# A change to a kernel

A Trainium2 kernel in Tile. Each change is traced through the code before it is run; then its result is given, and at the end why.

## The inputs

From the reference program:

~~~python
kernel_name = 'mk_adj_preln_d4_adj_256_d86bb6'
~~~

The reference program's inputs, by name, type and shape:

~~~text
x: float32 [128, 64, 256]
adj: float32 [64, 64]
L0_gnn_W1: float32 [512, 256]
L0_gnn_b1: float32 [512]
L0_gnn_g1: float32 [512]
L0_gnn_be1: float32 [512]
L0_gnn_W2: float32 [256, 512]
L0_gnn_b2: float32 [256]
L0_gnn_g2: float32 [256]
L0_gnn_be2: float32 [256]
L1_gnn_Wg0: float32 [256, 256]
L1_gnn_bg0: float32 [256]
L1_gnn_Wg1: float32 [256, 256]
L1_gnn_bg1: float32 [256]
L1_gnn_Wih: float32 [4, 1024, 256]
L1_gnn_Whh: float32 [4, 1024, 256]
L1_gnn_bih: float32 [4, 1024]
L1_gnn_bhh: float32 [4, 1024]
L2_gnn_Wqkv: float32 [256, 768]
L2_gnn_Wo: float32 [256, 256]
L3_gnn_W: float32 [256, 768]
~~~

## The kernel

This version passes the check below. Parts that the changes do not touch are left out, as marked.

~~~python
from contextlib import ExitStack
import concourse.bass as bass
import concourse.tile as tile
from concourse import mybir
from concourse.masks import make_identity
from concourse._compat import with_exitstack
F32 = mybir.dt.float32
AF = mybir.ActivationFunctionType
OP = mybir.AluOpType
AX = mybir.AxisListType
P = 128
EPS = 1e-5
# ... lines 13 to 36 left out
):
    nc = tc.nc
    B, T, D = x.shape
    H0 = w1t.shape[1]
    KD = D // P
# ... lines 42 to 44 left out
    SKIP = wih_t.shape[0]
    HEADS = 4
    HD = D // HEADS
    CH = 512
    NJ = CH // P
    NB = CH // T
    NCH = B * T // CH
    SUP = 2
    Q = P // 32
# ... lines 54 to 59 left out
    def pool(name, bufs, side="left"):
        stack = ExitStack()
        return stack.enter_context(tc.tile_pool(name=name, bufs=bufs, side=side,
# ... lines 63 to 78 left out
        nc.gpsimd.tensor_scalar(dst, src, eps, None, op0=OP.add)
# ... lines 80 to 117 left out
        ps = bank(f"idle_{name}")
        for i in range(n):
            nc.tensor.transpose(ps[:, :P], ident, ident)
    def ln_stats(src, name, tiles=range(NJ)):
# ... lines 122 to 141 left out
    def ln_apply(dst, src, mv, rstd, name, tiles=range(NJ), by_pool=False):
# ... lines 143 to 183 left out
    def to_tokens(src, name):
        banks = [bank(f"at{h}_{name}") for h in range(NJ // 2)]
        for j in range(NJ):
            for k in range(KD):
                f = j % 2 * D + k * P
                nc.tensor.transpose(banks[j // 2][:, f : f + P], src(k, j), ident)
        return banks
    dram = ctx.enter_context(tc.tile_pool(name="dram", bufs=4, space=bass.MemoryType.DRAM))
    def put(mid, name, tag="far", bufs=12):
        far = dram.tile([P, Q, CH * KD // Q], F32, tag=tag, name=f"far_{name}", bufs=bufs)
        nc.sync.dma_start(far, mid)
        return far
    def get(dst, far):
        src = far.rearrange("(a t) b n -> b t a n", a=Q)
        for b in range(Q):
            nc.sync.dma_start(dst[b * 32 : (b + 1) * 32], src[b])
    def reorder(dst, far, pairs):
        for i in range(2):
            for e in range(2):
                q = 2 * i + e if pairs else 2 * e + i
                v = far.rearrange("(x y n) (z r) d -> x y n z (r d)", x=2, y=2, r=2)
# ... lines 205 to 214 left out
    def add_squares(dst, base, src):
        for h in range(2):
            q = slice(h * Q // 2, (h + 1) * Q // 2)
            def part(a):
                return a.rearrange("p j (k q c) -> p q (j k) c", k=KD, q=Q)[:, q]
            nc.vector.tensor_add(part(dst), part(base), src[:, q].rearrange("p q (n c) -> p q n c", c=32))
    def bn_steps(stats, bn, pool, name, biased):
        n = stats.shape[1]
        mv = pool.tile([P, n, 2], F32, name=f"mv_{name}")
        sc = pool.tile([P, n], F32, name=f"sc_{name}")
        sh = pool.tile([P, n], F32, name=f"sh_{name}")
        for m in range(n):
            one = slice(m, m + 1)
            nc.vector.bn_aggr(mv[:, m, :], stats[:, m, :, :].rearrange("p c s -> p (c s)"))
            rsqrt(sc[:, one], mv[:, m, 1:2], EPS)
# ... lines 230 to 232 left out
            nc.vector.tensor_mul(sc[:, one], sc[:, one], bn[:, 1, one])
            nc.vector.tensor_mul(sh[:, one], mv[:, m, 0:1], sc[:, one])
            nc.vector.tensor_sub(sh[:, one], bn[:, 2, one], sh[:, one])
            if not biased:
                nc.vector.scalar_tensor_tensor(sh[:, one], bn[:, 0, one], sc[:, one], sh[:, one],
                                               op0=OP.mult, op1=OP.add)
            yield sc, sh
    def differences(engine, dst, b11, b12, b21, b22, third=None):
        t1, t2, t3, t4 = dst
        return [lambda: engine.tensor_tensor(t1, b12, b11, OP.subtract),
                lambda: ((third or engine).tensor_tensor(t3, b22, b12, OP.subtract),
                         engine.tensor_tensor(t2, b22, t1, OP.subtract)),
                lambda: engine.tensor_tensor(t4, b21, t2, OP.subtract)]
    GATES = (0, 2, 3, 1)
    wfar = {}
    st2 = const.tile([P, KD, NCH, 6], F32, name="st2")
# ... lines 249 to 256 left out
    st1 = w0.tile([P, KH, NCH, 6], F32, name="st1")
# ... lines 258 to 260 left out
    def load0(c):
        if c < NCH:
            xts[c] = l0.tile([P, NJ, D], F32, tag="xt", name=f"xt_{c}", bufs=3)
            nc.sync.dma_start(xts[c], xr[c])
    def moments0(c):
        return ln_moments(xts[c], f"a{c}", range(NJ)) if c < NCH else iter(())
    def shift0(c, late):
        for mv, rstd in late:
            nmr = small.tile([P, NJ], F32, tag=f"ln_nmr{NJ}", name=f"nmr_a{c}")
            nc.gpsimd.tensor_tensor(nmr, mv[:, :, 0], rstd, OP.mult)
            nc.gpsimd.tensor_scalar(nmr, nmr, -1.0, None, op0=OP.mult)
            shifts[c] = rstd, nmr
    def apply0(c, *tiles):
        if c >= NCH:
# ... lines 275 to 281 left out
    def aggregate0(c, by_both=True):
        aggs[c] = l0.tile([P, KD, CH], F32, tag="agg", name=f"agg_{c}")
        dst = aggs[c].rearrange("p k (j e t) -> p e (k j) t", e=2, t=T)
        for e, ps in enumerate(aggregate(hs.pop(c), ahat_t, f"a{c}")):
# ... lines 286 to 298 left out
        ps = bank(f"z1_{c}_{m}")
# ... lines 300 to 303 left out
    class Seven1:
        def __init__(self, c):
            self.c, self.banks = c, {}
            agg = aggs.pop(c)
# ... lines 308 to 326 left out
        def part(self, m, j):
# ... lines 328 to 330 left out
        def copy(self, m, j, tag):
            nc.scalar.copy(self.part(m, j), self.ps(tag))
        def add(self, m, j, tag):
            nc.vector.tensor_add(self.part(m, j), self.part(m, j), self.ps(tag))
        def c11(self):
            nc.gpsimd.tensor_tensor(self.part(0, 0), self.part(0, 0),
                                    self.z.rearrange("p (i n) -> p i n", i=2), OP.add)
# ... lines 338 to 353 left out
    class Seven2:
        def __init__(self, c):
            self.c, self.banks = c, {}
            self.b = {(k, j): a[:, :, halves2[j]] for k, a in enumerate(z1whole[c]) for j in range(2)}
# ... lines 358 to 381 left out
        def part(self, m, j):
            return z2[self.c][:, m, halves2[j]]
        def copy(self, m, j, tag):
            nc.scalar.copy(self.part(m, j), self.banks[tag])
        def add(self, m, j, tag):
            nc.vector.tensor_add(self.part(m, j), self.part(m, j), self.banks[tag])
        def stats(self, m):
            nc.vector.bn_stats(st2[:, m, self.c, :], z2[self.c][:, m, :])
    with tc.manual_schedule(engines={mybir.EngineType.PE, mybir.EngineType.DVE,
# ... lines 391 to 396 left out
        for c in range(2):
            xts[c] = l0.tile([P, NJ, D], F32, tag="xt", name=f"xt_{c}", bufs=3)
# ... lines 399 to 406 left out
        nc.vector.tensor_scalar(others, ident, -1.0, 1.0, op0=OP.mult, op1=OP.add)
# ... lines 408 to 412 left out
        next(late)
# ... lines 414 to 417 left out
        next(late)
        stats.append(next(late))
        ln_apply(hs[0], xts[0], *stats[0], "a00", parts[0])
        nc.vector.tensor_scalar(ahat_t, pt[:, :P], dinv, None, op0=OP.mult)
# ... lines 422 to 430 left out
        agg = aggs.pop(0)
# ... lines 432 to 440 left out
    with tc.manual_schedule(engines={mybir.EngineType.PE}):
# ... lines 442 to 445 left out
        w2_sb = l0b.tile([P, KH, D], F32, name="w2_sb", bufs=1)
        nc.gpsimd.dma_start(w2_sb, w2t.rearrange("(k p) f -> p k f", p=P))
        w1_sums = l0.tile([P, 4, D], F32, name="w1_sums", bufs=1)
        w2_sums = l0b.tile([P, 4, KH // 2, P], F32, name="w2_sums", bufs=1)
    tc.no_sync_barrier()
    def sums_of(dst, a):
        return [lambda d=d, u=u, v=v, op=op: nc.gpsimd.tensor_tensor(dst[:, d], u, v, op)
                for d, u, v, op in ((0, a[:, 0, 1], a[:, 1, 1], OP.add),
                                    (1, dst[:, 0], a[:, 0, 0], OP.subtract),
                                    (2, a[:, 0, 0], a[:, 0, 1], OP.subtract),
                                    (3, a[:, 1, 0], dst[:, 1], OP.subtract))]
    with tc.manual_schedule(engines={mybir.EngineType.PE, mybir.EngineType.DVE,
# ... lines 458 to 462 left out
        for _ in range(NJ):
            next(late)
# ... lines 465 to 468 left out
        next(late)
        sevens = {2: Seven1(2)}
        new_z1(1)
        agg = aggs.pop(1)
        load0(5)
        for m in range(KH):
            block1(1, m, agg)
            if m < NJ - 1:
                next(late)
# ... lines 478 to 484 left out
        for c in range(2, NCH - 1):
# ... lines 486 to 489 left out
            b = sevens[c + 1] = Seven1(c + 1) if c + 1 < NCH - 1 else None
# ... lines 491 to 493 left out
            next(late, None)
            next(late, None)
            if z:
                z.product(7, "X")
                z.add(1, 1, "X")
# ... lines 499 to 510 left out
            next(late, None)
            next(late, None)
# ... lines 513 to 517 left out
            if c > 6 and more:
                more.pop(0)()
# ... lines 520 to 525 left out
            a.add(0, 1, "Y")
        c = NCH - 1
        new_z1(c)
        agg = aggs.pop(c)
        for m in range(KH):
            if not m:
                a.product(7, "X")
                a.add(1, 1, "X")
# ... lines 534 to 542 left out
            else:
                sc1, sh1 = next(steps1)
# ... lines 545 to 549 left out
            next(steps1)
        sc1, sh1 = next(steps1)
# ... lines 552 to 554 left out
    with tc.manual_schedule(engines={mybir.EngineType.PE}):
        banks = product2([0, 1], True)
        close_l0()
        stage, close_stage = pool("stage", 1)
        wqkv_sb = stage.tile([P, KD, 3 * D], F32, name="wqkv_sb")
        wo_sb = stage.tile([P, KD, D], F32, name="wo_sb")
        bg0_sb = stage.tile([P, D], F32, name="bg0_sb")
        bg1_sb = const.tile([P, D], F32, name="bg1_sb")
        wg1_st = stage.tile([P, KD, D], F32, name="wg1_st")
        nc.sync.dma_start(wqkv_sb, wqkv.rearrange("(k p) f -> p k f", p=P))
# ... lines 565 to 568 left out
        wt = stage.tile([P, 3 * KD, D], F32, name="wt")
        c1 = stage.tile([P, KD, P], F32, name="c1")
        def weight_transposes(blocks):
            for f in blocks:
                ps = bank(f"wt_{f}")
                for k in range(KD):
                    nc.tensor.transpose(ps[:, k * P : (k + 1) * P],
                                        wqkv_sb[:, k, f * P : (f + 1) * P], ident)
                nc.vector.tensor_copy(wt[:, f, :], ps[:, :D])
        products = [wqkv_sb[:, :, i * D : (i + 1) * D] for i in range(2)]
        products_far = dram.tile([P, KD, 2 * D], F32, tag="wqv", name="wqv_far", bufs=1)
        def weight_products():
# ... lines 581 to 583 left out
                                 stop=True)
                nc.scalar.copy(c1[:, m, :], ps[:, :P])
                nc.scalar.mul(nc1[:, m, :], ps[:, :P], -1.0)
            for a in range(KD):
                for dst, lhs, rhs in ((products[0], 0, wt[:, KD : 2 * KD, :]),
                                      (products[1], 2 * KD, wo_sb)):
                    ps = bank(f"wp_{a}_{lhs}")
                    for f in range(KD):
# ... lines 592 to 631 stand in the diff
        sevens = {c: Seven2(c) for c in range(2, NCH - 1)}
# ... lines 633 to 641 stand in the diff
                for f in a.sums:
                    f()
                for m in range(KD):
                    result2(0, m, banks[0, m])
            if b:
                b.relu(0)
            if z:
                z.product(7, "X")
                z.add(1, 1, "X")
# ... lines 651 to 660 left out
            a.add(0, 0, "Z")
# ... lines 662 to 671 left out
            if z:
                z.stats(1)
            a.product(6, "X")
            a.copy(0, 1, "X")
            if b:
                b.sums[1]()
            else:
# ... lines 679 to 686 stand in the diff
                b.sums[2]()
            if c in (3, 4):
                for m in range(KD):
                    stats2(c - 3, m)
        weight_transposes(range(2))
        a.product(7, "X")
        a.add(1, 1, "X")
# ... lines 694 to 699 left out
    with tc.manual_schedule(engines={mybir.EngineType.PE}):
        c = NCH - 1
# ... lines 702 to 712 left out
    w1, close_w1 = pool("w1", 1)
    l1, close_l1 = pool("l1", 2)
    l1r, close_l1r = pool("l1r", 2, "right")
    wg0_sb = w1.tile([P, KD, D], F32, name="wg0_sb")
    wg1_sb = w1.tile([P, KD, D], F32, name="wg1_sb")
    nc.sync.dma_start(wg0_sb, wg0.rearrange("(k p) f -> p k f", p=P))
    nc.sync.dma_start(wg1_sb, wg1.rearrange("(k p) f -> p k f", p=P))
    bias = const.tile([P, SKIP, KG], F32, name="bias")
    bias2 = const.tile([P, SKIP, KG], F32, name="bias2")
# ... lines 722 to 729 stand in the diff
        for _ in range(min(n, len(coming))):
            p, q = coming.pop(0)
            wsets[p, q] = w1.tile([P, 15, P], F32, tag="wset", name=f"wset_{p}_{q}", bufs=6)
            nc.sync.dma_start(wsets[p, q], wfar[p, q])
    hTs = {}
    def scaled(y, c, m):
        one = slice(m, m + 1)
# ... lines 737 to 739 left out
        else:
            nc.vector.tensor_scalar(y[:, m, :], z2[c][:, m, :], sc2[:, one], sh2[:, one],
                                    op0=OP.mult, op1=OP.add)
    def conv_tile(c):
        t = l1.tile([P, KD * CH], F32, tag="cv", name=f"cv_{c}", bufs=2)
# ... lines 745 to 754 left out
    def bounded(v, banks):
        for m in range(KD):
            nc.vector.tensor_tensor(v[:, m, :].rearrange("p (j n) -> p j n", n=P),
                                    banks[m].rearrange("p (j n) -> p j n", n=P),
                                    nc1[:, m, None, :].to_broadcast([P, NJ, P]), OP.max)
# ... lines 760 to 766 left out
    def biased(u, banks):
        for t, ps in enumerate(banks):
            nc.vector.tensor_add(u[:, 2 * t : 2 * t + 2, :], ps, c2[:, None, :].to_broadcast([P, 2, D]))
    def to_hT(c, e, ps):
        hT = hTs[c // SUP].rearrange("p k (t i j e) -> p i e k j t", i=SUP, j=NJ, e=2)[:, c % SUP]
        for k in range(KD):
            nc.scalar.activation(hT[:, e, k], ps.rearrange("p (k j) t -> p k j t", k=KD)[:, k], AF.Relu)
    def first_convolutions(c):
# ... lines 775 to 783 left out
        for i, ps in enumerate(banks):
# ... lines 785 to 789 left out
        for i, part in enumerate(parts):
            ln_apply(h, xs[c], *stats[i], f"b{c}{i}", part)
            yield
        for e, ps in enumerate(aggregate(h, adjt_bd, f"b{c}")):
# ... lines 794 to 798 left out
        v = early[:, SUP + c]
# ... lines 800 to 803 left out
        for e, ps in enumerate(aggregate(h, adjt_bd, f"c{c}")):
            to_hT(c, e, ps)
        yield
    def convolutions(c):
# ... lines 808 to 815 left out
        far = put(mid, f"y{c}")
        dst = y.rearrange("p k (q n) -> p (k q) n", q=2)
        get(dst, far)
# ... lines 819 to 825 left out
        yield from apply_halves(h, xs[c], stats, f"b{c}")
        banks = aggregate(h, adjt_bd, f"b{c}")
        yield
        for e, ps in enumerate(banks):
# ... lines 830 to 834 left out
        yield
        banks = product_u(c, y)
        yield
        biased(h, banks)
        yield
        banks = aggregate(h, adjt_bd, f"c{c}")
        yield
        for e, ps in enumerate(banks):
# ... lines 843 to 849 stand in the diff
        m = n // 2
        bs = bias[:, p - 1, :]
        odd = nw % 2
        inner = nb // 2 if odd else nb
        def cols(s):
            return slice(s, s + (nw - 1) * p + 1, p)
        def tokens(k, s, j):
            v = hv[:, k, cols(s), :]
            if odd:
                return v[:, :, j * inner : (j + 1) * inner]
            return v[:, j * nw // 2 : (j + 1) * nw // 2, :]
        def folded(t):
            return t.rearrange("p (a b) -> p a b", b=inner)
# ... lines 863 to 868 left out
        gates = l1.tile([P, 4, KD, CH], F32, tag="gates", name=f"gates_{name}", bufs=1)
        cells = l1.tile([P, KD, CH], F32, tag="cell", name=f"cell_{name}", bufs=1)
        hn = l1.tile([P, KD, CH], F32, tag="hs", name=f"hs_{name}", bufs=1)
        hd = l1.tile([P, 4, CH // 2], F32, tag="hd", name=f"hd_{name}", bufs=1)
        def gate(q, c, part=slice(0, n)):
            return gates[:, q, c, part]
        def act(q, c, part, src):
            nc.scalar.activation(gate(q, c, part), src, AF.Tanh if q == 2 else AF.Sigmoid,
# ... lines 877 to 883 stand in the diff
                nc.vector.tensor_mul(natural(hv[:, c, cols(s), :]), columns_of(gate(3, c)),
# ... lines 885 to 892 stand in the diff
            b = {(k, j): tokens(k, s, j) for k in range(KD) for j in range(2)}
            for f in differences(nc.gpsimd, t[:4], b[0, 0], b[0, 1], b[1, 0], b[1, 1]):
                f()
            o = dict(zip((5, 6, 7, 4), t))
            for i, (kind, kj) in enumerate(((1, (0, 0)), (2, (1, 0)), (3, (1, 1)))):
                if odd:
                    nc.gpsimd.tensor_copy(t[4 + i], b[kj])
                o[kind] = t[4 + i] if odd else b[kj]
            return o
        b = {(k, j): hn[:, k, halves[j]] for k in range(KD) for j in range(2)}
        dh = differences(nc.vector, [hd[:, i, :m] for i in range(4)], b[0, 0], b[0, 1], b[1, 0], b[1, 1])
        oh = {i: folded(a) for i, a in {1: b[0, 0], 2: b[1, 0], 3: b[1, 1], 4: hd[:, 3, :m],
# ... lines 905 to 908 left out
        def first_acts(*qs):
            for q in qs:
                for c in range(KD):
                    nc.scalar.activation(
                        columns_of(gate(q, c)),
                        natural(banks[q, c][:, :n].rearrange("p (w b) -> p w b", b=nb)),
                        AF.Tanh if q == 2 else AF.Sigmoid, bias=bs[:, q * KD + c : q * KD + c + 1])
        def first_cell(c):
            nc.vector.tensor_mul(cells[:, c, :n], gate(0, c), gate(2, c))
            nc.scalar.activation(gate(2, c), cells[:, c, :n], AF.Tanh)
        products = [(q, c, k) for k in range(KD) for q in GATES[:3] for c in range(KD)]
        for at, (q, c, k) in enumerate(products):
            if at == 6:
                yield
            nc.tensor.matmul(
                banks[q, c][:, :n].rearrange("p (w b) -> p w b", b=nb), wsets[p, q][:, 2 * k + c, :],
                hv[:, k, : (nw - 1) * p + 1 : p, :], start=(k == 0), stop=(k == KD - 1))
# ... lines 926 to 929 left out
        for c in range(KD):
            new_state(0, c, every)
# ... lines 932 to 935 left out
        class Unit:
# ... lines 937 to 941 left out
            def product(self, kind, parts="xh"):
                tag = self.of[kind]
                for part in parts:
# ... lines 945 to 947 left out
                    i = "xh".index(part)
                    nc.tensor.matmul(folded(self.psum(kind)), wsets[p, self.q][:, BLOCKS[kind][i], :],
                                     (ox[self.s] if part == "x" else oh)[kind], start=first,
                                     stop=(part == "h"), skip_group_check=True)
            def copy(self, kind):
                nc.scalar.copy(gate(self.q, kind // 5, halves[kind // 5]), self.psum(kind))
            def add(self, dst, a, kind):
                nc.vector.tensor_add(gate(self.q, *dst), gate(self.q, *a), self.psum(kind))
            def c11(self):
                self.add((0, halves[0]), (0, halves[0]), 2)
            def u4(self):
                self.add((0, halves[1]), (1, halves[1]), 6)
            def c12(self):
                self.add((0, halves[1]), (0, halves[1]), 3)
            def c22(self):
                self.add((1, halves[1]), (1, halves[1]), 7)
            def act(self, part):
                if part == 0:
                    act(self.q, 0, every, gate(self.q, 0))
                elif part == 1:
                    act(self.q, 1, halves[1], gate(self.q, 1, halves[1]))
                else:
                    act(self.q, 1, halves[0], self.psum(4))
# ... lines 971 to 981 left out
        for s in range(1, p):
            last = s == p - 1
            B = [Unit(q, s) for q in (1, 3)]
            if not last:
# ... lines 986 to 992 left out
            if last:
# ... lines 994 to 999 left out
            A = [] if last else [Unit(q, s + 1) for q in (0, 2)]
            each(A, pe(5, "x"))
            def cell(c, part):
                nc.vector.tensor_mul(cells[:, c, part], cells[:, c, part], gate(1, c, part))
                nc.vector.tensor_add(cells[:, c, part], cells[:, c, part], gate(0, c, part))
                nc.scalar.activation(gate(2, c, part), cells[:, c, part], AF.Tanh)
            if last:
# ... lines 1007 to 1010 left out
                cell(0, every)
            else:
                for u in B:
                    each([u], do("u4"), do("c11"), do("c12"), do("act", 0))
                cell(0, every)
# ... lines 1016 to 1018 left out
            new_state(s, 0, every)
            if not last:
                dh[0]()
            each(A[1:], pe(3, "x"), pe(2, "x"))
            each(B, pe(4))
            B[0].act(2)
            cell(1, halves[1])
            B[1].act(2)
            cell(1, halves[0])
# ... lines 1028 to 1034 stand in the diff
                dh[2]()
            yield
    def residual(c, hT):
        i = c % SUP
        mid = l1r.tile([P, Q, CH * KD // Q], F32, tag="g", name=f"hm_{c}", bufs=3)
        for k in range(KD):
            for e in range(2):
                nc.vector.transpose(
                    mid.rearrange("p (e h) (j k c) -> p k e j h c", e=2, j=NJ, k=KD)[:, k, e],
                    hT[:, k, :].rearrange("p (h t i j e) -> p i e j h t", h=Q // 2, i=SUP, j=NJ,
                                          e=2)[:, i, e])
        far = put(mid, f"h{c}")
        yield
        dst = hT[:, i, :].rearrange("p (q n) -> p q n", q=Q)
        get(dst, far)
# ... lines 1050 to 1053 left out
    def single(b, m, name, yields):
        wide = b[0, 0].shape[1:]
        gates = l1.tile([P, 4, KD, CH], F32, tag="gates", name=f"gates_{name}", bufs=1)
        cells = l1.tile([P, KD, CH], F32, tag="cell", name=f"cell_{name}", bufs=1)
        more = l1.tile([P, KD, CH], F32, tag="hs", name=f"hs_{name}", bufs=1)
        bs = bias[:, 0, :]
        def folded(a):
            return a.rearrange("p (a b) -> p a b", b=wide[1]) if len(wide) > 1 else a
# ... lines 1062 to 1064 left out
        for i in range(4 * m // (2 * CH)):
            part = l1.tile([P, 7 * (T // 3) * NB], F32, tag="xd", name=f"xd_{name}_{i}", bufs=2)
            t += [folded(part[:, a : a + m]) for a in range(0, 2 * CH, m)]
# ... lines 1068 to 1070 left out
        ys, xs_ = [[bank(f"{n}_{name}_{g}", tag) for g, tag in enumerate(tags)]
# ... lines 1072 to 1074 left out
        def product(kind):
            for g in range(3):
                nc.tensor.matmul(folded(ps(g, kind)), wih1[:, g, KINDS1[kind], :], right[kind],
                                 start=kind in (2, 5, 1), stop=True, skip_group_check=True)
        def act(g, c, j, src=None):
            q = GATES[g]
            nc.scalar.activation(at(g, c, j), at(g, c, j) if src is None else src,
                                 AF.Tanh if q == 2 else AF.Sigmoid,
                                 bias=bs[:, q * KD + c : q * KD + c + 1])
        def cell(engine, c, j):
            engine.tensor_tensor(at(0, c, j), at(0, c, j), at(1, c, j), OP.mult)
        def tanh(c, j):
            nc.scalar.activation(at(0, c, j), at(0, c, j), AF.Tanh)
        def state(c, j):
            nc.vector.tensor_mul(b[c, j], folded(at(2, c, j)), folded(at(0, c, j)))
# ... lines 1090 to 1092 left out
        def add(dst, kind):
# ... lines 1094 to 1098 left out
        add((0, 0), 1)
        for g in range(3):
            act(g, 0, 0)
        cell(nc.gpsimd, 0, 0)
# ... lines 1103 to 1113 left out
        add((0, 1), 3)
        for g in range(3):
            act(g, 0, 1)
        cell(nc.gpsimd, 0, 1)
        product(7)
        add((1, 1), 7)
# ... lines 1120 to 1124 left out
        cell(nc.vector, 1, 1)
# ... lines 1126 to 1132 left out
        cell(nc.vector, 1, 0)
# ... lines 1134 to 1138 left out
    def lstms(sc, hT):
        hv = hT.rearrange("p k (t b) -> p k t b", t=T)
        def views(part):
            return {(k, j): part(hv[:, k, j * T // 2 : (j + 1) * T // 2, :]) for k in range(KD)
                    for j in range(2)}
        if sc:
            yield from single(views(lambda a: a.rearrange("p t b -> p (t b)")), CH, f"{sc}_1", range(4))
        else:
            for i in range(SUP):
# ... lines 1148 to 1154 stand in the diff
    def step(f):
        steps[f.__name__] = f
    def norm(c, l):
        st[c, "n" + l] = ln_stats(xs[c], f"n{l}_{c}")
    def apply(c, l, h):
        st[c, "h" + l] = h
        ln_apply(h, xs[c], *st.pop((c, "n" + l)), f"n{l}_{c}")
# ... lines 1162 to 1165 left out
    def to_pairs(c):
        far = put(xs[c], f"n{c}")
        yield
        reorder(xs[c], far, True)
        yield
    def ahead(c):
        yield from to_pairs(c)
        stats = ln_stats(xs[c], f"n2_{c}")
        yield
        h = l1r.tile([P, NJ, D], F32, tag="g", name=f"h2_{c}", bufs=3)
        yield from apply_halves(h, xs[c], stats, f"n2_{c}")
        mid = l1r.tile([P, Q, CH * KD // Q], F32, tag="g", name=f"nm_{c}", bufs=3)
        channel_squares(mid, h)
        far2[c] = put(mid, f"n2{c}", tag=f"n2{c}", bufs=1)
        yield
    def load2(c, hT):
# ... lines 1182 to 1192 stand in the diff
    tc.no_sync_barrier()
    with tc.manual_schedule(engines={mybir.EngineType.PE, mybir.EngineType.DVE, mybir.EngineType.Pool,
                                     mybir.EngineType.SP}):
        new_hT(0)
        early = l1.tile([P, 4, KD, CH], F32, tag="gates", name="early", bufs=1)
        convs = {c: (convolutions if c >= SUP else first_convolutions)(c) for c in range(NCH)}
        aheads = {c: ahead(c) for c in range(NCH - SUP)}
        for n, i in enumerate(START):
            if n == 5:
                nc.vector.tensor_add(c2, c2_ps[:, :D], bg1_sb)
                nc.vector.tensor_add(bias, bias, bias2)
            for at, fill, name in ((6, 16, "d"), (9, 6, "e"), (10, 6, "f")):
                if n == at:
# ... lines 1206 to 1212 stand in the diff
                                     mybir.EngineType.Activation, mybir.EngineType.SP}):
        last = NCH // SUP - 1
        for sc in range(last + 1):
            todo = {}
            def units(places, unit):
                for n in places:
                    todo.setdefault(n, []).append(unit)
            if sc > 1:
                units(LATE[:1], aheads[sc * SUP - 3])
            if sc < last:
                for i in range(SUP):
                    units((CONV if sc else FIRST)[i], convs[(sc + 1) * SUP + i])
                new_hT(sc + 1)
            if sc:
                for i in range(SUP):
                    units(RESIDUAL[i], residual((sc - 1) * SUP + i, hTs[sc - 1]))
            else:
                units([0], convs[1])
            if sc > 1:
                units(LATE[1:], aheads[sc * SUP - 3])
            if sc:
# ... lines 1234 to 1240 stand in the diff
                if sc == last and n in IDLE:
                    keep_busy(IDLE[n], f"l{n}")
                if sc == last and n == 8:
                    new_hT(sc + 1)
                    for c in range(SUP):
                        load2(c, hTs[sc + 1][:, c, :].rearrange("p (q n) -> p q n", q=Q))
            assert not todo
# ... lines 1248 to 1253 left out
    nc.sync.dma_start(wqv_sb, products_far)
# ... lines 1255 to 1257 left out
    def project_v(dst, hT, w, first, name, pairs=range(NJ // 2)):
# ... lines 1259 to 1267 left out
        ps = bank(f"p{m}_{name}")
# ... lines 1269 to 1272 left out
    def shifted(s, n, name):
        mx = small.tile([P, n], F32, tag=f"mx{n}", name=f"mx_{name}")
        nc.vector.tensor_reduce(mx, s, AX.X, OP.max)
        nc.gpsimd.tensor_tensor(s, s, mx[:, :, None].to_broadcast([P, n, T]), OP.subtract)
    def sums(s, n, name):
        sm = small.tile([P, n], F32, tag=f"sm{n}", name=f"sm_{name}")
        nc.vector.tensor_reduce(sm, s, AX.X, OP.add)
# ... lines 1280 to 1284 left out
    def transposed(dst, src, n, name):
        for b in range(0, n, NJ):
            w = min(n - b, NJ)
            ps = bank(f"tr_{name}_{b}")
            for i in range(w):
                nc.tensor.transpose(
                    ps[:, i * P : (i + 1) * P],
                    src[:, 2 * (b + i) : 2 * (b + i) + 2, :].rearrange("p r t -> p (r t)"), ident)
# ... lines 1293 to 1301 left out
    for l in "23":
# ... lines 1303 to 1305 left out
        steps["chan" + l] = lambda c, l=l: transposes(
            c, l, l2.tile([P, KD, CH], F32, tag="hT", name=f"hT{l}_{c}", bufs=1))
# ... lines 1308 to 1316 left out
    def copyq2(c):
        nc.vector.tensor_copy(st[c, "q2"][:, 1, :], st.pop((c, "q2b")))
# ... lines 1319 to 1325 left out
    def score2(c):
        q, hT = st.pop((c, "q2")), st[c, "hT2"]
        ps = bank(f"s2_{c}")[:, : NJ * T].rearrange("p (j t) -> p j t", t=T)
# ... lines 1329 to 1334 left out
        nc.vector.scalar_tensor_tensor(s, ps, float(D) ** -0.5,
                                       mask2[:, None, :].to_broadcast([P, NJ, T]),
                                       op0=OP.mult, op1=OP.add)
# ... lines 1338 to 1346 left out
    def turn2(c):
        st[c, "att2"] = att = l2.tile([P, NJ // 2, P], F32, tag="att2", name=f"att2_{c}")
        transposed(att, st.pop((c, "s2")), NJ // 2, f"2_{c}")
    @step
    def out2(c):
        att, v = st.pop((c, "att2")), st.pop((c, "v2"))
        ps = [bank(f"o2_{c}_{r}").rearrange("p (h d) -> p h d", d=D) for r in range(2)]
# ... lines 1354 to 1362 left out
    def keep(c):
        st[c, "far"] = put(xs[c], f"x{c}")
    @step
    def back(c):
        st[c, "x"] = x = l2.tile([P, NJ, D], F32, tag="x", name=f"x_{c}")
        reorder(x, st.pop((c, "far")), False)
    @step
    def square3(c):
        mid = l2.tile([P, Q, CH * KD // Q], F32, tag="mid", name=f"mid_{c}", bufs=1)
        channel_squares(mid, st.pop((c, "h3")))
        st[c, "far3"] = put(mid, f"h3{c}")
    @step
    def load3(c):
        hT = l2.tile([P, Q, CH * KD // Q], F32, tag="hT3", name=f"hT3_{c}")
        get(hT, st.pop((c, "far3")))
# ... lines 1378 to 1382 left out
        ps = project_t(KD * k + m, st[c, "hT3"], w3_sb, f"{'qk'[k]}3_{c}")
# ... lines 1384 to 1391 left out
    def ring_places():
        pool = l3[0]
        l3.append(pool.tile([P, 2, 4, P], F32, tag="ws", name="ws3", bufs=1))
        a = w3_sb[:, :, : 2 * D].rearrange("p k (i m f) -> p k m i f", i=2, m=KD)
        d = l3[1].rearrange("p i s f -> p s i f")
        for dst, x, y, op in ((0, a[:, 0, 1], a[:, 1, 1], OP.add), (1, d[:, 0], a[:, 0, 0], OP.subtract),
                              (2, a[:, 0, 0], a[:, 0, 1], OP.subtract),
                              (3, a[:, 1, 0], d[:, 1], OP.subtract)):
            nc.gpsimd.tensor_tensor(d[:, dst], x, y, op)
    @step
    def sums_h(c):
        hT = st[c, "hT3"]
        t = l3[0].tile([P, 4, CH // 2], F32, tag="td", name=f"td_{c}", bufs=1)
# ... lines 1405 to 1425 left out
    def qa(c):
        st[c, "qk"] = l3[0].tile([P, 2, KD, CH], F32, tag="qk", name=f"qk_{c}", bufs=1)
# ... lines 1428 to 1465 left out
    def norm3b(c):
        stats_of(c, range(2, NJ))
        mv = st.pop((c, "stats"))[1]
# ... lines 1469 to 1471 left out
    def scores(c):
        q, kk = st.pop((c, "q3")), st.pop((c, "k3"))
        st[c, "s3"] = s = l2.tile([P, NJ * HEADS, T], F32, tag="s3", name=f"s3_{c}")
        sv = s.rearrange("p (t m r j) k -> p r (t m) (j k)", m=KD, r=2, j=2)
        ps = [bank(f"s3_{c}_{r}").rearrange("p (t m j k) -> p t m j k", m=KD, j=2, k=T)
              for r in range(2)]
# ... lines 1478 to 1485 left out
    def masked(sv, ps):
        nc.vector.scalar_tensor_tensor(sv, ps, float(HD) ** -0.5,
                                       mask3[:, None, :].to_broadcast([P, ps.shape[1], 2 * T]),
                                       op0=OP.mult, op1=OP.add)
    @step
    def score3(c):
        s, sv, ps = scores(c)
# ... lines 1493 to 1509 left out
    def divide3(c):
        divided(st[c, "s3"], st.pop((c, "sm3")), NJ * HEADS, f"3_{c}")
    @step
    def turn3(c):
        st[c, "att3"] = att = l2.tile([P, NJ // 2 * HEADS, P], F32, tag="att3", name=f"att3_{c}")
        transposed(att, st.pop((c, "s3")), NJ // 2 * HEADS, f"3_{c}")
# ... lines 1516 to 1523 left out
    def out3(c):
        att, v = st.pop((c, "att3")), st.pop((c, "v3"))
        ps = [bank(f"o3_{c}_{r}").rearrange("p (t d) -> p t d", d=D) for r in range(2)]
# ... lines 1527 to 1530 left out
    def store(c):
        o = l2.tile([P, NJ, D], F32, tag="o", name=f"o_{c}")
        for r, ps in enumerate(st.pop((c, "o3"))):
# ... lines 1534 to 1536 left out
    def table(c):
        nc.scalar.activation(small.tile([P, 1], F32, tag="table", name="table"),
                             hTs[last][:, 0, :1], AF.Exp)
    ends = {NCH - SUP + i: residual(NCH - SUP + i, hTs[NCH // SUP - 1]) for i in range(SUP)}
    orders = {c: to_pairs(c) for c in ends}
    steps["res1"] = lambda c: next(ends[c])
    steps["pair1"] = lambda c: next(orders[c])
    def halves(f):
# ... lines 1545 to 1554 left out
    @halves
# ... lines 1556 to 1558 left out
    @halves
    def sum3(c, t):
        st[c, "sm3", t] = sums(st[c, "s3", t], N3, f"3{t}_{c}")
    @halves
    def divide3(c, t):
        divided(st[c, "s3", t], st[c, "sm3", t], N3, f"3{t}_{c}")
    @halves
# ... lines 1566 to 1568 left out
        ps = bank(f"tr_3{t}_{c}")
# ... lines 1570 to 1578 left out
    @halves
# ... lines 1580 to 1583 left out
    @halves
# ... lines 1585 to 1610 left out
    assert (NCH, SUP) == (16, 2)
# ... lines 1612 to 1615 left out
    with tc.manual_schedule(engines={mybir.EngineType.PE, mybir.EngineType.DVE,
# ... lines 1617 to 1623 left out
        run(THIRD, SUP + 1)
        run(ROUND.replace("exp3-3 q2+0 copyq2+0", "q2+0 copyq2+0 exp3-3"), SUP + 2)
        for c in range(SUP + 3, NCH - SUP - 1):
            run(ROUND, c)
        for c in range(NCH - SUP - 1, NCH - 1):
            run(NORM, c)
        run(ROUND.replace("load2+1", "").replace("qd-2", "qd-2 sums_h-1"), NCH - 1)
        run(LAST, NCH - 1)
# ... lines 1632 to 1634 left out
    psum.pop()[2]()
def kernel(**inputs):
    import numpy as np
    import concourse.bacc as bacc
    from concourse.bass_utils import run_bass_kernel_spmd
# ... lines 1640 to 1674 left out
~~~

## The check

Each version is built for the chip and then run in the instruction-level simulator with its race detector on. The run must end, and the outputs must be finite and agree with the reference within bounds. A version can fail by a data race, a semaphore race, a deadlock, NaN or inf, wrong values, a read of memory that it has not written, or a refusal by the build. The simulator fills memory that was never written with NaN and refuses most reads of bytes that still belong to an earlier tile. Tile gives a tile its slot at its first write; tiles of one tag take their slots in the order in which the code first writes them, while other ready work may be reordered; a deadlock over slots is found when the kernel is built.

## Change 1, to the kernel above

~~~diff
--- before.py
+++ after.py
@@ -592,40 +592,29 @@
                         nc.tensor.matmul(ps[:, :D], wt[:, lhs + f, a * P : (a + 1) * P],
                                          rhs[:, f, :], start=(f == 0), stop=(f == KD - 1))
                     nc.scalar.copy(dst[:, a, :], ps[:, :D])
-            nc.sync.dma_start(products_far, wqkv_sb[:, :, : 2 * D])
+            nc.scalar.dma_start(products_far, wqkv_sb[:, :, : 2 * D])
             ps = bank("c2")
             for k in range(KD):
                 nc.tensor.matmul(ps[:, :D], c1[:, k, :], wg1_st[:, k, :], start=(k == 0),
                                  stop=(k == KD - 1))
             return ps
-        def weight_sums(p, *sources):
-            n = len(sources)
-            name = "_".join(f"{p}{q}" for _, q in sources)
-            w = stage.tile([P, 16, P], F32, tag="ws", name=f"ws_{name}", bufs=2)
-            for i, (src, q) in enumerate(sources):
+        def weight_sums(p, q):
+            w = stage.tile([P, 16, P], F32, tag="ws", name=f"ws_{p}_{q}", bufs=2)
+            for i, src in enumerate((wih_t, whh_t)):
                 nc.sync.dma_start(
                     w[:, 8 * i : 8 * i + 4, :].rearrange("p (k c) f -> p k (c f)", k=KD),
                     src[p - 1].rearrange("(k p) f -> p k f", p=P)[:, :, q * D : (q + 1) * D])
             yield
-            v = w.rearrange("p (i b) f -> p i b f", i=2)[:, :n]
+            v = w.rearrange("p (i b) f -> p i b f", i=2)
             for dst, a, b, op in ((4, 1, 3, OP.add), (5, 4, 0, OP.subtract), (6, 0, 1, OP.subtract),
                                   (7, 2, 5, OP.subtract)):
                 nc.gpsimd.tensor_tensor(v[:, :, dst], v[:, :, a], v[:, :, b], op)
-            if p == 1:
-                for i, (_, q) in enumerate(sources):
-                    far = dram.tile([P, 7, P], F32, tag=f"ws{p}{q}", name=f"wfar_{p}_{q}", bufs=1)
-                    nc.sync.dma_start(far[:, :1], w[:, 8 * i : 8 * i + 1])
-                    nc.sync.dma_start(far[:, 1:], w[:, 8 * i + 2 : 8 * i + 8])
-                    wfar[p, q] = far
-            else:
-                far = dram.tile([P, 15, P], F32, tag=f"ws{p}{q}", name=f"wfar_{p}_{q}", bufs=1)
-                nc.sync.dma_start(far[:, :9], w[:, :9])
-                nc.sync.dma_start(far[:, 9:], w[:, 10:])
-                wfar[p, q] = far
+            far = dram.tile([P, 15, P], F32, tag=f"ws{p}{q}", name=f"wfar_{p}_{q}", bufs=1)
+            nc.sync.dma_start(far[:, :9], w[:, :9])
+            nc.sync.dma_start(far[:, 9:], w[:, 10:])
+            wfar[p, q] = far
             yield
-        wanted = [(p, (wih_t, q), (whh_t, q)) for p in range(2, SKIP + 1) for q in GATES]
-        wanted[6:6] = [(1, (wih_t, GATES[0]), (wih_t, GATES[1]))]
-        wanted[7:7] = [(1, (wih_t, GATES[2]))]
+        wanted = [(p, q) for p in range(2, SKIP + 1) for q in GATES]
     tc.no_sync_barrier()
     with tc.manual_schedule(engines={mybir.EngineType.PE, mybir.EngineType.DVE,
                                      mybir.EngineType.Activation, mybir.EngineType.Pool}):
@@ -633,9 +622,9 @@
         sevens[2].relu(2, 3, 0, 1)
         for c in range(2, NCH - 1):
             a, b, z = sevens[c], sevens.get(c + 1), sevens.get(c - 1)
-            weights = [weight_sums(*wanted.pop(0)) for _ in range(1 + (len(wanted) == 7)) if wanted]
-            for w in weights:
-                next(w)
+            weights = weight_sums(*wanted.pop(0)) if wanted else None
+            if weights:
+                next(weights)
             a.product(2, "Z")
             if c == 2:
                 a.begin()
@@ -679,8 +668,8 @@
                 new_h1(c + 1)
                 for k in range(KH):
                     relu2(c + 1, k)
-            for w in weights:
-                next(w)
+            if weights:
+                next(weights)
             a.product(3, "Y")
             a.add(0, 1, "Y")
             if b:
@@ -722,8 +711,20 @@
     nc.sync.dma_start(bias, bih)
     nc.sync.dma_start(bias2, bhh)
     wih1 = w1.tile([P, 3, 7, P], F32, name="wih1")
-    for i, q in enumerate(GATES[:3]):
-        nc.sync.dma_start(wih1[:, i], wfar[1, q])
+    def load_single():
+        rest = l1.tile([P, KD, CH], F32, tag="cell", name="wih1_rest", bufs=1)[:, 0, : 3 * P]
+        rest = rest.rearrange("p (g f) -> p g f", g=3)
+        for g, q in enumerate(GATES[:3]):
+            raw = wih_t[0].rearrange("(k p) (q f) -> p k q f", p=P, f=D)[:, :, q]
+            nc.sync.dma_start(wih1[:, g, 0], raw[:, 0, :P])
+            nc.sync.dma_start(rest[:, g], raw[:, 0, P:])
+            nc.sync.dma_start(wih1[:, g, 1:3], raw[:, 1].rearrange("p (c f) -> p c f", c=KD))
+        yield
+        w = wih1.rearrange("p g s f -> p s g f")
+        for dst, a, b, op in ((3, rest, w[:, 2], OP.add), (4, w[:, 3], w[:, 0], OP.subtract),
+                              (5, w[:, 0], rest, OP.subtract), (6, w[:, 1], w[:, 4], OP.subtract)):
+            nc.gpsimd.tensor_tensor(w[:, dst], a, b, op)
+        yield
     coming = [(p, q) for _ in range(NCH // SUP) for p in range(2, SKIP + 1) for q in GATES]
     wsets = {}
     def load_sets(n):
@@ -843,7 +844,7 @@
             to_hT(c, e, ps)
             yield
     BLOCKS = {1: (0, 8), 2: (2, 9), 3: (7, 14), 4: (3, 10), 5: (4, 11), 6: (5, 12), 7: (6, 13)}
-    def lstm(p, hv, name):
+    def lstm(p, hv, name, follows):
         nb = hv.shape[3]
         nw = hv.shape[2] // p
         n = nb * nw
@@ -877,7 +878,7 @@
                                  bias=bs[:, q * KD + c : q * KD + c + 1])
         halves = [slice(0, m), slice(m, n)]
         every = slice(0, n)
-        def new_state(s, c, part):
+        def new_state(s, c, part, engine=nc.vector):
             if s < p - 1:
                 nc.vector.tensor_mul(hn[:, c, part], gate(3, c, part), gate(2, c, part))
             elif part == every:
@@ -885,8 +886,8 @@
                                      columns_of(gate(2, c)))
             else:
                 j = halves.index(part)
-                nc.vector.tensor_mul(tokens(c, s, j), folded(gate(3, c, part)),
-                                     folded(gate(2, c, part)))
+                engine.tensor_tensor(tokens(c, s, j), folded(gate(3, c, part)),
+                                     folded(gate(2, c, part)), OP.mult)
         def operands_x(s):
             t = l1.tile([P, 7 * (T // 3) * NB], F32, tag="xd", name=f"xd_{name}_{s}", bufs=2)
             t = [folded(t[:, i * m : (i + 1) * m]) for i in range(7 if odd else 4)]
@@ -1028,7 +1029,7 @@
             new_state(s, 1, halves[1])
             if not last:
                 dh[1]()
-            new_state(s, 1, halves[0])
+            new_state(s, 1, halves[0], nc.gpsimd if follows and last else nc.vector)
             if last:
                 load_sets(2)
             else:
@@ -1148,7 +1149,7 @@
                 yield from single(views(lambda a: a[:, :, i * NB : (i + 1) * NB]), CH // 2, f"{sc}_1_{i}",
                                   (1, 3))
         for p in range(2, SKIP + 1):
-            yield from lstm(p, hv, f"{sc}_{p}")
+            yield from lstm(p, hv, f"{sc}_{p}", p == SKIP and sc < NCH // SUP - 1)
     def new_hT(sc):
         hTs[sc] = l1r.tile([P, KD, SUP * CH], F32, tag="hT", name=f"hT_{sc}")
     st, steps = {}, {}
@@ -1182,11 +1183,12 @@
         get(hT, far2[c])
         st[c, "hT2"] = hT.rearrange("p a (k n) -> p k a n", k=KD)
     RESIDUAL = (0, 3, 4), (2, 5, 6)
-    CONV = (4, 4, 5, 6, 7, 8, 9, 10, 10), (6, 8, 9, 9, 10, 11, 12, 13, 14, 15, 16, 17, 18, 20)
-    BEGUN = 13, 15, 16, 17, 18
+    CONV = (3, 4, 4, 5, 6, 7, 8, 9, 10, 10), (3, 4, 4, 11, 12, 13, 14, 15, 16, 17, 18, 20)
+    BEGUN = (11, 13, 14, 16), (17, 19)
+    BEGUN_FIRST = (13, 15, 16, 18), (19, 21)
     FIRST = (0, 2, 3, 4, 4, 5, 6, 7, 8, 9, 10, 11, 12, 12), (3, 6, 7, 8, 8, 13, 14, 15, 16, 17, 18, 19, 20, 20)
-    AHEAD = (4, 5, 10, 12, 14, 18), (6, 7)
-    LATE = 4, 5, 6, 7
+    AHEAD = (4, 5, 7, 8, 14, 15), (6, 7)
+    LATE = 5, 6, 8, 9
     IDLE = {5: 4, 7: 18, 9: 10, 13: 14, 15: 8}
     FINAL = (4, 5, 10, 12, 12, 14), (6, 7, 11, 14, 14, 16)
     START = (0, 1, 0, 0, 0, 1, 0, 1, 1, 0, 0, 1, 1, 0, 1)
@@ -1206,7 +1208,11 @@
                     keep_busy(fill, name)
             next(convs[i])
             if n == 1:
+                singles = load_single()
+                next(singles)
                 load_sets(6)
+            if n == 9:
+                next(singles)
     banks_of("psum1", x=2, y=2, z=2, ps=2)
     tc.no_sync_barrier()
     with tc.manual_schedule(engines={mybir.EngineType.PE, mybir.EngineType.DVE, mybir.EngineType.Pool,
@@ -1234,7 +1240,8 @@
                 for i in range(SUP):
                     units((FINAL if sc == last else AHEAD)[i], aheads[(sc - 1) * SUP + i])
             if sc + 1 < last:
-                units(BEGUN, convs[(sc + 2) * SUP])
+                for i in range(SUP):
+                    units((BEGUN if sc else BEGUN_FIRST)[i], convs[(sc + 2) * SUP + i])
             for n, _ in enumerate(lstms(sc, hTs[sc])):
                 for u in todo.pop(n, ()):
                     next(u)
~~~

### Trace

1. Hunks, in order.
 - `products_far` store moves from `nc.sync` to `nc.scalar`.
 - `weight_sums` loses its `p == 1` branch and takes one `(p, q)`; stage tag `ws` and DRAM tags `ws{p}{q}` remain.
 - The weights loop uses one generator or `None`.
 - `wih1` is now built by `load_single`, with scratch `rest` in l1 tag `cell` (one slot) and four Pool ops.
 - `lstm` takes `follows`; one `new_state` may run on Pool and writes `hT`.
 - `CONV`, `BEGUN`, `AHEAD`, `LATE` change and `BEGUN_FIRST` appears.
 - The START loop calls `load_single` at n=1 and n=9.
 - `BEGUN` now starts both chunks of the superchunk after next.

2. `nc.scalar.dma_start(products_far, wqkv_sb[:, :, : 2 * D])`. Its bytes come from `nc.scalar.copy(dst[:, a, :], ps[:, :D])` on the same engine. Does issue order suffice? It does not by itself, but these are tile accesses and Tile gives the DMA a wait on the copies. The copies precede it in ACT order, so that wait cannot block what it waits for. The Trainium skill lists ACT as an HWDGE issuer, and the copy neither casts nor accumulates. The reader, `nc.sync.dma_start(wqv_sb, products_far)`, depends on the DRAM tile.

3. `wanted`. The loop runs c = 2..14, since the code asserts `(NCH, SUP) == (16, 2)`: 13 trips. The old list popped 14 entries with one double trip, which fits SKIP = 4: 12 + 2. The new list has 12 entries; c = 2..13 pop one each and c = 14 gets `None`, guarded by both `if weights:` lines. Each generator gets two `next` calls and has two yields, so there is no StopIteration. `wfar[p, q]` is filled for every p = 2..4 that `load_sets` reads. The printed reader of `wfar[1, q]` is deleted with its writer.

4. `load_single` values. The old blocks are b0..b3 = (k0c0, k0c1, k1c0, k1c1), b4 = b1+b3, b5 = b4−b0, b6 = b0−b1, b7 = b2−b5, and the store dropped b1. Thus places 0..6 were b0, b2, b3, b4, b5, b6, b7. Now place 0 is `raw[:, 0, :P]` = b0, `rest` is b1 and places 1:3 are b2, b3. Place 3 = rest + w2 = b1+b3; place 4 = w3 − w0 = b5; place 5 = w0 − rest = b6; place 6 = w1 − w4 = b2−b5 = b7. All seven agree.

5. Shapes. With KD = 2 (blocks 0..3 as two k by two c), D = 256. `raw` is [128, 2, 256]; `raw[:, 1]` split by c gives [128, 2, 128], matching `wih1[:, g, 1:3]`. `rest` takes 384 of 512 columns and becomes [128, 3, 128], like `w[:, dst]`. Everything is fp32 in SBUF, so Pool may use it.

6. Slot of `rest`. Could `cell`, with one buffer, jam? `rest` is written at START n=1 and last read by the Pool ops at n=9; START has 15 entries, so both calls happen. The printed next claimants, `cell_...` in `single` and `lstm`, come in the following block. Pool's four ops wait only for six-plus-three DMAs already issued and for each other, so the slot becomes free. Whether `first_convolutions` uses that tag is in lines left out. The `wih1` matmuls are in `single`, after n=9 in program order, and those that read places 3 to 6 have a Tile dependency on the Pool writes.

7. The Pool state write. `engine.tensor_tensor(tokens(c, s, j), folded(gate(3, c, part)), folded(gate(2, c, part)), OP.mult)` is the same product as `tensor_mul`. Operands are SBUF: `hT` view and `gates`; no PSUM, which the Trainium skill forbids to GpSimd. Are cross-core stale reads possible? Inputs and output share partitions, and ACT's Tanh into gate 2 is a tracked write. With `last`, `s < p - 1` is false and the part is `halves[0]`, so the `else` arm runs. Mid values of `s` pass `nc.vector`. `residual` in the next superchunk reads `hT` on DVE after a tracked dependency; reuse of `gates` likewise waits for this read.

8. Generator call counts. `FIRST` gives each convolution 14 calls. New even chunk: CONV[0] has 10 plus BEGUN[0] 4 = 14. Odd: 12 + 2 = 14. `BEGUN_FIRST` is also 4 and 2. Started at sc = 0..5 for chunks 4..15; finished at sc = 1..6. AHEAD[0] has 6; odd 2 plus LATE 4 = 6, as before.

9. Does n = 21 exist for `assert not todo`? The old code needed 20. `single` appears to yield four in all. Per-`lstm` yields occur three times over, and per-s yields 1+2+3 = 6 times; not-last yields 0+1+2 = 3. The total is thus 4 plus a multiple of 3, and at least 21, hence at least 22: index 21 exists. Some yield lines are hidden, so this rests on that form.

10. PSUM bank order. Could an early chunk's call stall PE while another holds banks? The odd chunk's visible tail is call 10 product_u, 11 biased, 12 aggregate, 13 and 14 `to_hT`. In CONV[1], after two begun calls, calls 6..14 fall at 11..18, 20. Old BEGUN ran calls 1..5 at 13, 15, 16, 17, 18, inside the same windows (odd calls 8..13 at 13..18), so those five calls coexist with held banks. New overlap: even calls 1..4 at 11, 13, 14, 16; next odd calls 1, 2 at 17, 19; and odd 3..5 at n=3, 4, 4 beside even 5..7. Odd never goes beyond call 5 until n=11, after even ends at 10.

11. Slots `cv`, two buffers. At n=17 three convolutions are open, but the finishing one issues its last read of `y` or `h`, the `aggregate` of call 12, at n=17 ahead of the new chunk's first call. At sc = 0, call 12 is at 19, ahead of the third's first call, also at 19. Two slots suffice on the printed reads. `convolutions` writes `hT` only in calls 13 and 14, at n=10 or later, after RESIDUAL's last call at 6.

12. Tag `g`, three slots: odd ahead's h2 spans n=6..9 and its nm comes at 9; even ahead's h2 spans 8..15. At n=9 that is three printed tiles. If the convolution's hidden `h` also lives there, even call 12 at n=9 is queued before `LATE[1:]`, so its last read precedes nm. The `hm` tiles drain by DMA from n=0 and 2. No cycle shows.

13. Weighing: arithmetic, counts and legality close. The riskiest new access is the `rest` scratch in `cell`, closed by `if n == 9: next(singles)` before any printed later `cell` tile; the residual risk is a slot deadlock from the new schedule in hidden lines. The forecast is a pass.

Verdict before the run: it passes the check (chance of passing: 82 in 100).

### Result

The version passed the check. It also gave the right result on a Trainium2 chip.

## Why change 1 passed

A near version deadlocked:

~~~text
DeadlockException: Deadlock detected!
Tile agg1_b5_4824 (needed by I-4826, InstMatmult from kernel.py::171) is waiting for a slot of tag 'ps' of pool 'psum1' (bufs=2); all of that tag's slots are held by agg0_b5_4823, agg1_c4_4659.
Tile wset_4_3_4926 (needed by I-4927, InstDMACopy from kernel.py::733) is waiting for a slot of tag 'wset' of pool 'w1' (bufs=6); all of that tag's slots are held by wset_3_0_4216, wset_3_1_4504, wset_3_2_4218, wset_3_3_4502, wset_4_0_4564, wset_4_2_4566.
If the tiles on a line above must be live at the same time, raise bufs= for their tag or give some of them another tag.
  line 1673, in kernel: with tile.TileContext(nc) as tc:
~~~

From that version to this one (the hunks that bear on the fault; 6 others are left out):

~~~diff
--- before.py
+++ after.py
@@ -1183,5 +1184,5 @@
         st[c, "hT2"] = hT.rearrange("p a (k n) -> p k a n", k=KD)
     RESIDUAL = (0, 3, 4), (2, 5, 6)
-    CONV = (3, 4, 4, 5, 6, 7, 8, 9, 10, 12), (3, 4, 4, 11, 12, 13, 14, 15, 16, 17, 18, 20)
+    CONV = (3, 4, 4, 5, 6, 7, 8, 9, 10, 10), (3, 4, 4, 11, 12, 13, 14, 15, 16, 17, 18, 20)
     BEGUN = (11, 13, 14, 16), (17, 19)
     BEGUN_FIRST = (13, 15, 16, 18), (19, 21)
~~~

The tight place is the tag `ps`, given two banks by `banks_of("psum1", x=2, y=2, z=2, ps=2)`. An `aggregate` of one convolution fills both (`agg0_`, `agg1_`), and `agg1_c` stays live until `to_hT(c, e, ps)` for e = 1, the 14th call. So the even chunk's last call must be issued before the odd chunk's next `aggregate`.

Line that keeps it: `CONV = (3, 4, 4, 5, 6, 7, 8, 9, 10, 10), (3, 4, 4, 11, ...)`. After four begun calls, even calls 13 and 14 both fall at 10; the odd chunk's sixth call is at 11.

The near version ended the even tuple with `10, 12`. Chunks 4 and 5 are the first pair under `CONV`, at sc = 1. `agg1_c4` was then still held when chunk 5 ran at 11. The message agrees: `agg1_b5_4824` waits for `ps`, held by `agg0_b5_4823` and `agg1_c4_4659`. `agg0_b5` took the bank freed by call 13 at 10; the other needed call 14, issued later. That chunk 5's `aggregate` is its sixth call is likely; some yields are unprinted. The `wset_4_3` wait is likely a consequence, as `load_sets` is called inside the stalled `lstm`. The rule comes from the message and the code.

The trace in hindsight. Step 10 decided it: "Odd never goes beyond call 5 until n=11, after even ends at 10" is what the near version broke by ending at 12. Recounted, it holds: even calls 5 to 14 at 3, 4, 4, 5, 6, 7, 8, 9, 10, 10; odd call 6 at 11.

Step 13's "riskiest new access is the `rest` scratch" is not borne out: this version passed with it, and the near run deadlocked over `ps`, so the tight place was the `CONV` schedule of step 10.

Steps 9 and 12, and step 6 on `first_convolutions`, leaned on left-out lines. The pass settles their doubts for this build: `assert not todo` held, and no slot deadlock over `cell`, `cv` or `g` was found.

To carry over. When a schedule of interleaved generators sharing a two-bank PSUM tag is moved, list for each generator the call that first writes the banks and the one that last reads them, and check that the last read is issued before another generator's next pair.
